# A change to a kernel

A Trainium2 kernel in raw Bass. Each change is traced through the code before it is run; then its result is given, and at the end why.

## The inputs

The reference program's inputs, by name, type and shape:

~~~text
x: float32 [50000, 128]
src: int32 [25000]
dst: int32 [25000]
edge_attr_128: float32 [25000, 128]
edge_type_8: int32 [25000]
edge_weight: float32 [25000]
L0_gnn_w1a: float32 [128, 64]
L0_gnn_b1a: float32 [64]
L0_gnn_w1b: float32 [64, 64]
L0_gnn_b1b: float32 [64]
L0_gnn_w2a: float32 [64, 256]
L0_gnn_b2a: float32 [256]
L0_gnn_w2b: float32 [256, 256]
L0_gnn_b2b: float32 [256]
L0_gnn_wl: float32 [256, 128]
L0_gnn_bl: float32 [128]
L1_gnn_bases: float32 [4, 128, 128]
L1_gnn_w_comp: float32 [8, 4]
L2_gnn_W: float32 [128, 128]
L2_gnn_bias: float32 [128]
L3_gnn_W: float32 [3, 128, 128]
L3_gnn_att_src: float32 [3, 128]
L3_gnn_att_dst: float32 [3, 128]
L3_gnn_W_e: float32 [3, 128, 128]
L3_gnn_att_edge: float32 [3, 128]
L3_gnn_bias: float32 [3, 128]
L3_gnn_ln_gamma: float32 [3, 128]
L3_gnn_ln_beta: float32 [3, 128]
~~~

## The kernel

This version passes the check below. Parts that the changes do not touch are left out, as marked.

~~~python
from contextlib import ExitStack
import numpy as np
import concourse.bass as bass
from concourse import mybir
F32 = mybir.dt.float32
I32 = mybir.dt.int32
BF16 = mybir.dt.bfloat16
ALU = mybir.AluOpType
ACT = mybir.ActivationFunctionType
AXX = mybir.AxisListType.X
N = 50000
E = 25000
D = 128
H = 64
CE = 127
G4 = 4
# ... lines 17 to 19 left out
AG = CHUNKS // G4
SLOTS = 128 * CHUNKS
GN = 128 * G4
DG = -(-N // GN)
NPAD = DG * GN
XW = D + 4
MW = D + 1
COPIES = 28
RE = 2 * CE
EPS = 1e-5
FAR = 1 << 17
BIG = 1e30
# ... lines 32 to 44 stand in the diff
    while n or a:
        w = None
        if own and len(plan) > 1:
            w = own.pop(0)
        elif pieces and at >= ready[pieces[0][0]]:
            w = pieces.pop(0)
# ... lines 51 to 57 stand in the diff
    return plan
def steps(eng, count, lag, step, first=1):
    full = (count - 1) // UN
# ... lines 61 to 65 left out
    for i in range(full * UN, count + lag):
        step(i // UN, i % UN)
def written_out(count, lag, step):
    for i in range(count + lag):
# ... lines 70 to 72 left out
def wait(eng, sem, value):
    if not isinstance(value, int) or value > 0:
        eng.wait_ge(sem, value)
class Chain:
    def __init__(self, eng, sem, per):
        self.eng, self.sem, self.per, self.j = eng, sem, per, per
# ... lines 79 to 85 left out
    def last(self, hold=None):
        if hold:
            hold(self.eng, (self.sem, self.n * self.per + self.j))
# ... lines 89 to 93 left out
class Net:
# ... lines 95 to 97 left out
    def scope(self, phase):
        ctx = ExitStack()
        nc = self.nc
        def sb(name, shape, dt=F32):
            return ctx.enter_context(nc.sbuf_tensor(f"{phase}_{name}", shape, dt))
        def ps(name, shape=(128, 512)):
            return ctx.enter_context(nc.psum_tensor(f"{phase}_{name}", list(shape), F32))
        sems = []
        def sem(name):
            sems.append(nc.alloc_semaphore(name=f"{phase}_{name}"))
            return sems[-1]
# ... lines 109 to 112 left out
        return ctx, sb, ps, sem
    def part(self, name):
        mem = ExitStack()
        nc = self.nc
        def sb(n, shape, dt=F32):
            return mem.enter_context(nc.sbuf_tensor(f"{name}_{n}", shape, dt))
        def ps(n, shape=(128, 512)):
            return mem.enter_context(nc.psum_tensor(f"{name}_{n}", list(shape), F32))
        return mem, sb, ps
    def allocate(self, ctx):
# ... lines 123 to 126 left out
        def sb(name, shape, dt=F32):
            return ctx.enter_context(nc.sbuf_tensor(name, shape, dt))
        def dram(name, rows, width, dt=F32):
            return nc.dram_tensor(name, (rows, width), dt, kind="Internal").ap()
        self.ident = sb("ident", [128, 128])
# ... lines 132 to 145 left out
        self.wx = sb("wx", [D, 3, XW])
        self.bet = sb("bet", [128, D]); self.wgam = sb("wgam", [D, D]); self.mean_col = sb("mean_col", [D, 1])
        self.cxt = sb("cxt", [D, 3]); self.ca = sb("ca", [128, 3])
        self.goes = sb("goes", [ROWP, 256]); self.pre = sb("pre", [ROWP, 256]); self.flag_goes = sb("flag_goes", [1, ROWP])
        self.eps = sb("eps", [128, 1])
# ... lines 151 to 153 left out
        self.th = [dram(f"t_gat{l}", SLOTS + NPAD, XW) for l in range(3)]
# ... lines 155 to 162 left out
    def allocate_early(self, ctx):
        nc = self.nc
        def sb(name, shape, dt=F32):
            return ctx.enter_context(nc.sbuf_tensor(name, shape, dt))
# ... lines 167 to 185 left out
        self.wg = sb("wg", [D, D])
# ... lines 187 to 189 left out
    def hold(self, eng, *waits):
        waits = [(sem, v if isinstance(v, int) else eng.to_reg(v)) for sem, v in waits]
        eng.wait_ge(self.begun, 1)
        for sem, value in waits:
            wait(eng, sem, value)
    def slots(self, t, k, u, lag=0):
        v = t[0:SLOTS, :].rearrange("(p c) f -> p c f", p=128)
        return v[:, bass.ds((UN * k + u - lag) * G4, G4), :]
    def nodes(self, t, k, u, lag=0, base=SLOTS):
        v = t[base:base + NPAD, :].rearrange("(g p j) f -> g p j f", p=128, j=G4)
        return v[bass.ds(UN * k + u - lag, 1), :, :, :].rearrange("g p j f -> p (g j) f")
    def weights_parts(self, sb, ps, sem):
# ... lines 202 to 208 left out
        p_t = ps("p_t"); p_w = ps("p_w"); p_c = ps("p_c"); p_x = ps("p_x"); mean2 = sb("mean2", [128, 6]); even = sem("even")
        loaded, ready, folded, turned, kept, made = (
            sem("w_loaded"), sem("ready"), sem("folded"), sem("w_turned"), sem("kept"), sem("made"))
# ... lines 212 to 245 left out
        def fill(pool):
            nc.gpsimd.memset(self.ident[:], 0.0).then_inc(ready, 1)
            nc.gpsimd.memset(ones[:], 1.0).then_inc(ready, 1)
            nc.gpsimd.memset(self.eps[:], EPS).then_inc(ready, 1)
            nc.gpsimd.memset(spread[:, 3, :], 0.0).then_inc(zeroed, 1)
            nc.gpsimd.memset(begin[:], 0.0).then_inc(self.begun, 1)
            pool.wait_ge(ready, 3)
            nc.gpsimd.affine_select(out=self.ident[:], in_=self.ident[:], compare_op=ALU.not_equal,
                                    fill=1.0, base=0, pattern=[[-1, 128]],
                                    channel_multiplier=1).then_inc(ready, 1)
            nc.gpsimd.iota(self.iota[:], pattern=[[1, 128]], base=0, channel_multiplier=0,
                           allow_small_or_imprecise_dtypes=True).then_inc(ready, 1)
        def fold(dve):
# ... lines 259 to 261 left out
            dve.wait_ge(ready, 5)
            for n, (w, v) in enumerate(((wraw, asr), (wraw, adr), (we, aer))):
                nc.vector.tensor_tensor(prod[:, n], w[:], v[:], ALU.mult).then_inc(folded, 1)
            nc.vector.memset(self.wx[:], 0.0).then_inc(folded, 1)
            nc.vector.memset(self.cx[:], 0.0).then_inc(folded, 1)
            dve.wait_ge(folded, 5)
            nc.vector.tensor_copy(self.wx[:, :, 0:D], wraw[:]).then_inc(folded, 1)
            nc.vector.tensor_reduce(self.wx[:, :, D], prod[:, 0], AXX, ALU.add).then_inc(folded, 1)
            nc.vector.tensor_reduce(self.wx[:, :, D + 2], prod[:, 1], AXX, ALU.add).then_inc(folded, 1)
# ... lines 271 to 276 left out
            nc.vector.tensor_copy(w2bt[:].rearrange("p a b -> p (a b)"), p_t[:]).then_inc(kept, 1)
            nc.vector.tensor_reduce(mean2[:, 0:1], p_x[:, 3 * D:4 * D], AXX, ALU.add).then_inc(even, 1)
# ... lines 279 to 283 left out
            nc.vector.tensor_scalar(self.wg[:], p_x[:, 3 * D:4 * D], mean2[:, 0:1], None, ALU.subtract).then_inc(kept, 1)
            nc.vector.tensor_scalar(self.bg[:], self.bg[:], mean2[:, 1:2], None, ALU.subtract).then_inc(even, 1)
            nc.vector.tensor_tensor(self.bases[:], self.bases[:], self.over(mean2[:, 2:6], D), ALU.subtract).then_inc(even, 1)
            nc.vector.memset(self.mean_col[:], 1.0 / D).then_inc(kept, 1)
            nc.vector.tensor_scalar(self.wgam[:], self.ident[:], -1.0 / D, gcol[:, 2:3], ALU.add, ALU.mult).then_inc(kept, 1)
# ... lines 289 to 291 left out
            nc.vector.tensor_copy(self.cx[:, 1:3, :], p_c[:, 0:2 * XW].rearrange("p (a b) -> p a b", a=2)).then_inc(kept, 1)
# ... lines 293 to 298 left out
            nc.vector.tensor_reduce(mean[:, 0, :], self.wx[:, :, 0:D], AXX, ALU.add).then_inc(kept, 1)
# ... lines 300 to 306 left out
            over = lambda n: mean[:, n, :].rearrange("p (l o) -> p l o", o=1).to_broadcast([128, 3, D])
# ... lines 308 to 337 left out
    def segments_parts(self, sb, ps, sem):
# ... lines 339 to 400 left out
        def find(dve):
# ... lines 402 to 418 left out
            at = lambda t: halves(t[:])[:, :, 1:128]
# ... lines 420 to 484 left out
    def phase_start(self):
        nc = self.nc
        ctx, sb, ps, sem = self.scope("st")
        with ctx:
            w_load, w_store, w_fill, w_fold, w_turn, ready = self.weights_parts(sb, ps, sem)
# ... lines 490 to 519 left out
    def ring_rows(self, rounds, group):
        if isinstance(group, int) and group == AG - 1:
            return 16 * (G4 * (rounds - 1) + len(self.filled(group)))
        return 16 * G4 * rounds
# ... lines 524 to 580 left out
    def norm_apply(self, out, rows, rs, nb, tiles=range(G4)):
        for j in tiles:
            last = self.nc.scalar.activation(out[:, j, :], rows[:, j, :], ACT.Identity,
                                             bias=nb[:, j:j + 1], scale=rs[:, j:j + 1])
# ... lines 585 to 587 left out
    def dense_part(self, block, sem, pool_program):
        nc, a = self.nc, self.a
        mem, sb, ps = self.part("de")
        with mem:
# ... lines 592 to 600 left out
            p_x, p_a, p_b, p_o = (ps(n) for n in ("p_x", "p_a", "p_b", "p_o"))
            p_c = ps("p_c", (128, 2, 512))
            p_h = ps("p_h", (128, 2, 512))
# ... lines 604 to 808 left out
    def select_group(self, m, k, u, lag, weight=None, tiles=range(G4)):
# ... lines 810 to 841 left out
        for w, sem in enumerate(sems):
# ... lines 843 to 848 left out
    def gin1_part(self, block, sem, xs, arrived, turned, taken):
        nc, a = self.nc, self.a
        mem, sb, ps = self.part("g1")
        with mem:
            fl = sb("fl", [128, UN, GN], BF16)
            at = sb("at", [D, 2, GN]); rt = sb("rt", [D, 2, GN]); ha = sb("ha", [H, GN]);
# ... lines 855 to 858 left out
            p_t = ps("p_t", (128, 2, 512)); p_x, p_r, p_a, p_b, p_h = (
                ps(n) for n in ("p_x", "p_r", "p_a", "p_b", "p_h"))
# ... lines 861 to 979 left out
                        nc.vector.tensor_tensor_scan(at[:, w], fl[:, v], p_t[:, w], first, ALU.mult, ALU.add).then_inc(s["dve_s"], 1)
# ... lines 981 to 1006 left out
    def phase_dense_gin1(self):
        nc = self.nc
        ctx, sb, ps, sem = self.scope("dg")
        with ctx:
            ring = sb("g_ring", [128, UN, G4, MW])
# ... lines 1012 to 1016 left out
    def phase_gin2(self):
        nc = self.nc
        ctx, sb, ps, sem = self.scope("g2")
        with ctx:
            ring = sb("ring", [128, UN, G4, H]); xd = sb("xd", [128, UN, G4, D]); fl = sb("fl", [128, UN, GN], BF16)
            at = sb("at", [H, 2, GN]); rt = sb("rt", [H, 2, GN])
# ... lines 1023 to 1025 left out
            p_t = ps("p_t", (128, 2, 512))
            p_c0, p_c1 = (ps(n) for n in ("p_c0", "p_c1")); p_o = ps("p_o", (128, 2, 512))
            garr = [sem(f"garr{u}") for u in range(UN)]
# ... lines 1029 to 1126 left out
            def _(act):
                def step(k, u):
                    i = UN * k + u
                    def rectify(t):
                        if live(k, u, 3, AG):
                            act.wait_ge(s["pe_c"], 2 * (i - 3) + t + 1)
                            wait(act, s["pe_o"], i - 4)
                            nc.scalar.activation(hh[:, (u - 3) % 2, t, :], (p_c0, p_c1)[t][:], ACT.Relu,
                                                 bias=self.b2a[:, t:t + 1]).then_inc(s["act_c"], 1)
# ... lines 1136 to 1157 left out
            def _(dve):
# ... lines 1159 to 1213 left out
                def step(k, u):
# ... lines 1215 to 1230 left out
                    if live(k, u, 1, AG):
# ... lines 1232 to 1240 left out
                        nc.vector.tensor_tensor_scan(at[:, w], fl[0:H, f], p_t[0:H, w], start, ALU.mult, ALU.add).then_inc(s["dve_s"], 1)
                    if live(k, u, 2, AG):
                        dve.wait_ge(s["dve_s"], i - 1)
                        wait(dve, s["pe_c"], 2 * (i - 3))
                        nc.vector.tensor_tensor(rt[:, u % 2], self.hidden(i - 2), at[:, u % 2], ALU.add).then_inc(s["dve_r"], 1)
# ... lines 1246 to 1258 left out
    def phase_rgcn(self):
        nc = self.nc
        ctx, sb, ps, sem = self.scope("rg")
        with ctx:
            ring = sb("ring", [128, UN, G4, D]); x1 = sb("x1", [128, UN, G4, D])
# ... lines 1264 to 1267 left out
            p_t = ps("p_t"); p_b = [ps(f"p_b{j}") for j in range(G4)]; p_s = [ps(f"p_s{w}") for w in range(2)]
            garr = [sem(f"garr{u}") for u in range(UN)]
# ... lines 1270 to 1298 left out
            def _(pe):
                def step(k, u):
# ... lines 1301 to 1319 left out
                    if live(k, u, 0, AG):
                        pe.wait_ge(garr[u], self.ring_rows(k + 1, i))
# ... lines 1322 to 1334 left out
            def _(act):
                def step(k, u):
# ... lines 1337 to 1375 left out
                    if live(k, u, 6, AG):
# ... lines 1377 to 1379 left out
                        nc.scalar.activation(sd[:, w], ss[:, w], ACT.Sqrt, bias=self.eps[:], scale=1.0 / D).then_inc(s["act_sd"], 1)
# ... lines 1381 to 1383 left out
                    if live(k, u, 0, AG):
                        act.wait_ge(s["pe_t"], i + 1)
                        wait(act, s["pe_b"], (i - 1) * G4)
                        nc.scalar.activation(gt[:, u % 2, :], p_t[:], ACT.Copy).then_inc(s["act_t"], 1)
                    norm((0, 1))
                    carry(3)
                    if live(k, u, 5, AG):
# ... lines 1391 to 1393 left out
                        nc.scalar.activation(sq[:, w % 2], r[:, w], ACT.Square).then_inc(s["act_sq"], 1)
# ... lines 1395 to 1398 left out
            def _(dve):
                parts = Chain(dve, sem("parts"), 4)
                def step(k, u):
# ... lines 1402 to 1433 left out
                    if live(k, u, 6, AG):
# ... lines 1435 to 1437 left out
                        nc.vector.reciprocal(rs[:, w], sd[:, w]).then_inc(s["dve_rs"], 1)
# ... lines 1439 to 1443 left out
                    if live(k, u, 8, AG):
# ... lines 1445 to 1448 left out
                        nc.vector.tensor_tensor(z[:, u % 2, 2:4, :], x2[:, w, 2:4, :], self.over(dis, D), ALU.mult).then_inc(s["dve_z"], 1)
# ... lines 1450 to 1455 left out
    def gat_rows(self, xt, p_h, layer, tiles=range(G4)):
# ... lines 1457 to 1460 left out
    def mean_squares(self, p_q, sq):
        for j in range(G4):
            last = self.nc.tensor.matmul(p_q[:, j:j + 1], sq[:, j * D:(j + 1) * D], self.mean_col[:], start=True, stop=True)
        return last
    def over(self, col, width):
        return col.rearrange("p (c o) -> p c o", o=1).to_broadcast([128, col.shape[1], width])
    def gat_rows_out(self, rows, p_h, inv=None, half=(0, 1)):
        for b in half:
# ... lines 1469 to 1471 left out
            else:
                last = self.nc.vector.tensor_tensor(rows[:, 2 * b:2 * b + 2, :], t, self.over(inv[:, 2 * b:2 * b + 2], XW), ALU.mult)
        return last
    def gat_att(self, rows, p_h, group, half=(0, 1)):
        for b in half:
            last = self.nc.vector.tensor_copy(self.att_s[:, bass.ds(group * G4 + 2 * b, 2), :],
                                              p_h[:, b, 0:2 * XW].rearrange("p (b f) -> p b f", b=2)[:, :, D:D + 3])
        return last
    def phase_gcn(self):
        nc = self.nc
        ctx, sb, ps, sem = self.scope("gc")
        with ctx:
            ring = sb("ring", [128, UN, G4, D]); x2 = sb("x2", [128, UN, G4, D]); fl = sb("fl", [128, UN, GN], BF16)
# ... lines 1485 to 1495 stand in the diff
            block = ctx.enter_context(nc.Block())
            @block.gpsimd
            def _(pool):
                for i in range(AG):
                    self.gather_group(pool, i, self.row4_i, self.t4, ring, D, garr, s["pe_t"])
            @block.sync
# ... lines 1502 to 1507 stand in the diff
                        sp.dma_start(fl[:, u], f).then_inc(arrivedf[u], 16)
                    if live(k, u, 1, AG):
                        w = (u - 1) % UN
                        wait(sp, s["dve_v"], i - 1 - UN + 1)
# ... lines 1512 to 1515 left out
                        sp.dma_start(self.slots(self.x3, k, u, 7), x3[:, w]).then_inc(outx[w], 16)
                    if live(k, u, 9, AG):
                        w = (u - 9) % 2
                        sp.wait_ge(s["act_h"], i - 8)
                        sp.dma_start(self.slots(self.th[0], k, u, 9), h0[:, w]).then_inc(outh[w], 16)
# ... lines 1521 to 1535 stand in the diff
                        for j in range(G4):
                            t = nc.tensor.transpose(p_x[:, j * D:(j + 1) * D], x3[:, (u - 7) % UN, j, :], self.ident[:])
# ... lines 1538 to 1552 stand in the diff
                def step(k, u):
                    i = UN * k + u
                    if live(k, u, 5, AG):
# ... lines 1556 to 1558 left out
                        nc.scalar.activation(sd[:, w], ss[:, w], ACT.Sqrt, bias=self.eps[:], scale=1.0 / D).then_inc(s["act_sd"], 1)
                    if live(k, u, 8, AG):
# ... lines 1561 to 1563 left out
                        for b in range(2):
                            last = nc.scalar.activation(h0[:, u % 2, 2 * b:2 * b + 2, :], p_h[:, b, 0:2 * XW].rearrange("p (b f) -> p b f", b=2), ACT.Copy)
                        last.then_inc(s["act_h"], 1)
                        act.wait_ge(s["act_h"], i - 7)
                        nc.scalar.activation(self.att_s[:, bass.ds((i - 8) * G4, G4), :], h0[:, u % 2, :, D:D + 3], ACT.Copy).then_inc(s["act_att"], 1)
                    if live(k, u, 7, AG):
                        act.wait_ge(s["pe_x"], i - 6)
                        wait(act, s["pe_h"], i - 7)
                        nc.scalar.activation(x3t[:], p_x[:], ACT.Copy).then_inc(s["act_x"], 1)
                    if live(k, u, 6, AG):
                        w = (u - 6) % UN
                        act.wait_ge(s["dve_rs"], i - 5)
                        self.stored(act, outx, k, u, 6)
                        wait(act, s["pe_x"], i - 6 - UN + 1)
                        for j in range(G4):
                            last = nc.scalar.activation(x3[:, w, j, :], v[:, w, j, :], ACT.Copy, scale=rs[:, w, j:j + 1])
                        last.then_inc(s["act_x3"], 1)
                    if live(k, u, 4, AG):
                        w = u % UN
# ... lines 1583 to 1588 stand in the diff
                def step(k, u):
                    i = UN * k + u
                    if live(k, u, 3, AG):
# ... lines 1592 to 1594 left out
                    if live(k, u, 3, AG):
                        w = (u - 3) % UN
                        dve.wait_ge(s["pe_g"], i - 2)
# ... lines 1598 to 1604 stand in the diff
                    if live(k, u, 1, AG):
                        f, w = (u - 1) % UN, (u - 1) % 2
                        dve.wait_ge(s["pe_t"], i)
                        dve.wait_ge(arrivedf[f], 16 * (k + (0 if u < 1 else 1)))
                        wait(dve, s["pe_g"], i - 2)
                        if isinstance(i, int) and i == 1:
                            start = 0.0
# ... lines 1612 to 1618 stand in the diff
                        wait(dve, s["act_x3"], i - 5 - UN + 1)
                        nc.vector.reciprocal(rs[:, w], sd[:, w]).then_inc(s["dve_rs"], 1)
                    if live(k, u, 4, AG):
                        w = u % UN
# ... lines 1623 to 1634 stand in the diff
            nh = sb("nh", [128, UN, G4, XW]); nnt = sb("nnt", [D, 2, GN]); nsq = sb("nsq", [D, 2, GN])
            nsd = sb("nsd", [128, 2, G4]); ninv = sb("ninv", [128, 2, G4])
            ah = sb("ah", [128, UN, G4, XW]); fl = sb("fl", [128, UN, GN], BF16)
            tt = sb("tt", [D, NT, GN]); ant = sb("ant", [D, 2, GN]); asq = sb("asq", [D, 2, GN])
# ... lines 1639 to 1647 left out
            p_nt, p_at, p_q, p_w = ps("p_nt"), ps("p_at"), ps("p_q"), ps("p_w")
            p_nh = ps("p_nh", (128, 2, 512)); p_ah = ps("p_ah", (128, 2, 512))
            narr = [sem(f"narr{u}") for u in range(UN)]; aarr = [sem(f"aarr{u}") for u in range(UN)]; farr = [sem(f"farr{u}") for u in range(UN)]
            nout = [sem(f"nout{u}") for u in range(3)]; aout = [sem(f"aout{u}") for u in range(3)]
            got = [sem(f"got{b}") for b in range(len(batches))]
# ... lines 1653 to 1659 left out
            else:
                nhn = sb("nhn", [128, 3, G4, XW]); ahn = sb("ahn", [128, 3, G4, XW])
            pe_nt, act_nt, act_nq, pe_nq, pe_nh, dve_ninv, dve_nhn = (
                sem(n) for n in ("pe_nt", "act_nt", "act_nq", "pe_nq", "pe_nh", "dve_ninv", "dve_nhn"))
# ... lines 1664 to 1669 left out
            idp = self.ident[0:ROWP, 0:ROWP]
            halves = lambda x: x.rearrange("q (p j) -> q j p", j=2)
# ... lines 1672 to 1685 stand in the diff
            items = [x for tick in made for x in tick]
            place = {x: k for k, x in enumerate(items)}
# ... lines 1688 to 1693 left out
            last_rows = (N - (DG - 1) * GN) // G4
            batch_of = lambda g: [b for b, (r0, r1) in enumerate(batches) if 2 * r0 <= g * G4 < 2 * r1][0]
            block = ctx.enter_context(nc.Block())
            @block.gpsimd
            def _(pool):
# ... lines 1699 to 1702 left out
                if last_layer:
# ... lines 1704 to 1710 left out
                                in_=x[:, k % XR, j, :], in_offset=None, bounds_check=N - 1,
                                oob_is_err=False).then_inc(xput[k % XR], 16)
# ... lines 1713 to 1725 stand in the diff
                    wait(sp, dve_as, g - UN + 1)
                    flags = self.flags[g * GN:(g + 1) * GN].rearrange("(o n) -> o n", o=1).to_broadcast([128, GN])
                    sp.dma_start(fl[:, g % UN], flags).then_inc(farr[g % UN], 16)
                def sums(i):
                    if i + 2 < AG:
                        load(i + 2)
                    if 0 <= i - 4 < AG and not last_layer:
                        g = i - 4
                        sp.wait_ge(dve_ahn, g + 1)
                        sp.dma_start(self.slots(self.th[layer + 1], 0, g), ahn[:, g % 3]).then_inc(aout[g % 3], 16)
# ... lines 1736 to 1742 left out
                def result(k):
                    kind, g = items[k]
                    if kind == "n":
# ... lines 1746 to 1748 left out
                        sp.dma_start(t, x[0:min(128, (N - g * GN) // G4), k % XR]).then_inc(xout[k % XR], 16)
# ... lines 1750 to 1759 left out
                for t, (n, a, w) in enumerate(plan):
                    if n is not None:
                        nodes(n)
                    if a is not None:
                        sums(a)
                    if last_layer:
                        for k in produced(t):
                            after_item(k)
                if last_layer:
                    for k in range(len(items), len(items) + 6):
                        after_item(k)
                    for u in range(XR):
                        k = max(k for k in range(len(items)) if k % XR == u)
                        wait(sp, xout[u], sent[k])
# ... lines 1774 to 1792 stand in the diff
                        self.mean_squares(p_q, nsq[:, g % 2]).then_inc(pe_nq, 1)
                        pe.wait_ge(act_nt, g + 1)
                        if last_layer:
                            wait(pe, dve_y, place["n", g - 2] + 1 if g >= 2 else 0)
                            for j in range(G4):
                                t = nc.tensor.matmul(p_nh[:, g % 2, j * D:(j + 1) * D], nnt[:, g % 2, j * D:(j + 1) * D], self.wgam[:],
                                                     start=True, stop=True)
                            t.then_inc(pe_nh, 1)
                        else:
                            wait(pe, dve_nhn, g)
                            self.gat_rows(nnt[:, g % 2], p_nh, layer + 1).then_inc(pe_nh, 1)
                def sums(i):
# ... lines 1805 to 1811 left out
                    if 0 <= i - 3 < AG:
# ... lines 1813 to 1815 left out
                        self.mean_squares(p_q, asq[:, g % 2]).then_inc(pe_aq, 1)
# ... lines 1817 to 1823 left out
                        else:
                            wait(pe, dve_ahn, g)
                            self.gat_rows(ant[:, g % 2], p_ah, layer + 1).then_inc(pe_ah, 1)
# ... lines 1827 to 1882 left out
                for n, a, w in plan:
                    if n is not None:
                        nodes(n)
                    if a is not None:
                        sums(a)
                    if w is not None:
                        if w[0] is None:
                            own_weights(w[1])
                        else:
                            weights(*w)
            @block.scalar
# ... lines 1894 to 1906 stand in the diff
                        nc.scalar.activation(nsd[:, g % 2], p_q[:, 0:G4], ACT.Sqrt, bias=self.eps[:]).then_inc(act_sd, 1)
                def sums(i):
# ... lines 1909 to 1915 left out
                    if 0 <= i - 2 < AG:
# ... lines 1917 to 1919 left out
                        nc.scalar.activation(ant[:, g % 2], tt[:, g % NT], ACT.Identity, bias=bias).then_inc(act_at, 1)
                        nc.scalar.activation(asq[:, g % 2], tt[:, g % NT], ACT.Square, bias=bias).then_inc(act_aq, 1)
                    if 0 <= i - 3 < AG:
# ... lines 1923 to 1925 left out
                        nc.scalar.activation(asd[:, g % 2], p_q[:, 0:G4], ACT.Sqrt, bias=self.eps[:]).then_inc(act_sd, 1)
# ... lines 1927 to 1938 left out
                def root(k):
                    act.wait_ge(dve_ss, k + 1)
                    wait(act, dve_inv2, k - XR + 1)
                    nc.scalar.activation(sd2[:, k % XR], ssy[:, k % XR], ACT.Sqrt, bias=self.eps[:], scale=1.0 / D).then_inc(act_sd2, 1)
# ... lines 1943 to 1948 left out
                def square(k):
                    act.wait_ge(dve_y, k + 1)
                    wait(act, dve_ss, k - 1)
                    nc.scalar.activation(sqy[:, k % 2], x[:, k % XR], ACT.Square).then_inc(act_qy, 1)
                def after_item(k):
                    for lag, work in ((1, square), (3, root), (5, result)):
                        if 0 <= k - lag < len(items):
                            work(k - lag)
# ... lines 1957 to 1963 stand in the diff
                        if last_layer and 0 <= a - 3 < AG:
                            after_item(place["a", a - 3])
                    if w is not None and w[0] is not None:
                        weights(*w)
                if last_layer:
# ... lines 1969 to 1971 left out
            def _(dve):
# ... lines 1973 to 1986 left out
                def result(k):
# ... lines 1988 to 1990 left out
                    nc.vector.reciprocal(inv2[:, u], sd2[:, u]).then_inc(dve_inv2, 1)
                    if items[k][0] == "n":
                        dve.wait_ge(dve_inv2, k + 1)
                        nc.vector.tensor_tensor(x[:, u, 2:4, :], x[:, u, 2:4, :], self.over(inv2[:, u, 2:4], D), ALU.mult).then_inc(dve_res, 1)
                def row_sum(k):
                    dve.wait_ge(act_qy, k + 1)
# ... lines 1997 to 2003 stand in the diff
                            wait(dve, dve_y, place["n", g - 2] + 1 if g >= 2 else 0)
                            nc.vector.reciprocal(ninv[:, g % 2], nsd[:, g % 2]).then_inc(dve_ninv, 1)
                            dve.wait_ge(pe_nh, g + 1)
                            dve.wait_ge(dve_ninv, g + 1)
                            row_update(place["n", g], p_nh[:, g % 2], ninv[:, g % 2])
                            return
                        wait(dve, dve_nhn, g - 1)
                        nc.vector.reciprocal(ninv[:, g % 2], nsd[:, g % 2]).then_inc(dve_ninv, 1)
                        dve.wait_ge(pe_nh, g + 1)
                        wait(dve, nout[g % 3], 16 * (g // 3))
                        dve.wait_ge(dve_ninv, g + 1)
                        self.gat_rows_out(nhn[:, g % 3], p_nh, ninv[:, g % 2]).then_inc(dve_nhn, 1)
                def sums(i):
                    if 0 <= i - 1 < AG:
# ... lines 2018 to 2031 left out
                        nc.vector.tensor_tensor_scan(tt[:, g % NT], fl[:, g % UN], p_at[:], first, ALU.mult, ALU.add).then_inc(dve_as, 1)
# ... lines 2033 to 2040 left out
                    if 0 <= i - 3 < AG:
                        g = i - 3
                        dve.wait_ge(act_sd, roots["a", g])
                        if last_layer:
                            wait(dve, dve_y, place["a", g - 2] + 1 if g >= 2 else 0)
                            nc.vector.reciprocal(ainv[:, g % 2], asd[:, g % 2]).then_inc(dve_ainv, 1)
# ... lines 2047 to 2051 left out
                        nc.vector.reciprocal(ainv[:, g % 2], asd[:, g % 2]).then_inc(dve_ainv, 1)
# ... lines 2053 to 2057 left out
                def own_weights(part):
                    if part == 0:
# ... lines 2060 to 2072 left out
                        nc.vector.tensor_tensor(own[:], own[:], self.deg[:, :, 1 + layer], ALU.add).then_inc(dve_k, 1)
# ... lines 2074 to 2087 left out
                    if part == 3:
# ... lines 2089 to 2092 left out
                        nc.vector.scalar_tensor_tensor(out=base[:], in0=fill[:], scalar=self.ca[0:ROWP, layer:layer + 1],
                                                       in1=self.edge_t[:, layer], op0=ALU.add, op1=ALU.add).then_inc(dve_k, 1)
# ... lines 2095 to 2172 left out
                def after_item(k):
                    for lag, work in ((2, row_sum), (4, result)):
                        if 0 <= k - lag < len(items):
                            work(k - lag)
                for t, (n, a, w) in enumerate(plan):
                    if w is not None:
                        if w[0] is None:
                            own_weights(w[1])
                        else:
# ... lines 2182 to 2188 stand in the diff
                        if last_layer and 0 <= a - 3 < AG:
                            after_item(place["a", a - 3])
                if last_layer:
                    for k in range(len(items), len(items) + 4):
                        after_item(k)
def resnorm_gnn(nc, args, out):
    net = Net(nc, args, out)
    with ExitStack() as ctx:
        net.allocate(ctx)
        with ExitStack() as early:
            net.allocate_early(early)
# ... lines 2200 to 2204 left out
        for layer in range(3):
# ... lines 2206 to 2235 left out
~~~

## The check

Each version is built for the chip and then run in the instruction-level simulator with its race detector on. The run must end, and the outputs must be finite and agree with the reference within bounds. A version can fail by a data race, a semaphore race, a deadlock, NaN or inf, wrong values, a read of memory that it has not written, or a refusal by the build. The simulator fills memory that was never written with NaN and refuses most reads of bytes that still belong to an earlier tile.

## Change 1, to the kernel above

~~~diff
--- before.py
+++ after.py
@@ -32,13 +32,14 @@
 UN = 4
 FIRST = 24
 EVERY = 5
+EARLY = 24
 XR = 10
 BATCHES = ((0, 32), (32, 64), (64, ROWP))
 LAST_BATCHES = ((0, ROWP),)
 PLAN = BATCHES, (96, 190, 290), 2.6, 2.6
 LAST_PLAN = LAST_BATCHES, (280,), 3.4, 5.0
-def gat_plan(batches, ready, node_time, sum_time):
-    n, a = list(range(DG + 4)), list(range(AG + 6))
+def gat_plan(batches, ready, node_time, sum_time, groups=DG):
+    n, a = list(range(groups + 4)), list(range(AG + 6))
     pieces = [(b, part) for b in range(len(batches)) for part in range(9 if b else 8)]
     own = [(None, part) for part in range(4)]
     plan, at, open_to = [], 0.0, 0
@@ -51,7 +52,7 @@
         i = a.pop(0) if a and (a[0] < open_to or open_to == AG) else None
         plan.append((n.pop(0) if n else None, i, w))
         at += node_time * (plan[-1][0] is not None) + sum_time * (i is not None)
-        if not n and i is None:
+        if pieces and not n and i is None:
             at = max(at, ready[pieces[0][0]])
         if w is not None and w[1] == (8 if w[0] else 7):
             open_to = 2 * batches[w[0]][1] // G4
@@ -1485,11 +1486,19 @@
             at = sb("at", [D, 2, GN]); v = sb("v", [128, UN, G4, D]); sq = sb("sq", [128, 2, G4, D])
             x3 = sb("x3", [128, UN, G4, D]); x3t = sb("x3t", [D, GN]); h0 = sb("h0", [128, 2, G4, XW])
             ss = sb("ss", [128, UN, G4]); sd = sb("sd", [128, UN, G4]); rs = sb("rs", [128, UN, G4])
-            p_t = ps("p_t", (128, 2, 512)); p_g = ps("p_g", (128, 2, 512)); p_x = ps("p_x"); p_h = ps("p_h", (128, 2, 512))
+            nh = sb("nh", [128, G4, XW]); nnt = sb("nnt", [D, GN]); nsq = sb("nsq", [D, GN])
+            nsd = sb("nsd", [128, G4]); ninv = sb("ninv", [128, G4]); nhn = sb("nhn", [128, G4, XW])
+            p_nt, p_n, p_q = ps("p_nt"), ps("p_n"), ps("p_q")
+            p_t = ps("p_t"); p_g = ps("p_g"); p_x = ps("p_x"); p_h = ps("p_h", (128, 2, 512))
             garr = [sem(f"garr{u}") for u in range(UN)]
             arrived = [sem(f"arrived{u}") for u in range(UN)]
             arrivedf = [sem(f"arrivedf{u}") for u in range(UN)]
             outx = [sem(f"outx_{u}") for u in range(UN)]; outh = [sem(f"outh_{u}") for u in range(2)]
+            narr, nout = sem("narr"), sem("nout")
+            pe_nt, act_nt, act_nq, pe_nq, act_nsd, dve_ninv, pe_n, dve_n = (
+                sem(n) for n in ("pe_nt", "act_nt", "act_nq", "pe_nq", "act_nsd", "dve_ninv", "pe_n", "dve_n"))
+            pairs = p_n[:, 0:2 * XW].rearrange("p (j f) -> p j f", j=2)
+            early = lambda i, lag: [(i - lag) // 2] if i >= lag and (i - lag) % 2 == 0 and (i - lag) // 2 < EARLY else []
             names = ("pe_t", "dve_s", "pe_g", "dve_b", "dve_v", "act_sq", "dve_ss", "act_sd", "dve_rs", "act_x3",
                      "pe_x", "act_x", "pe_h", "act_h", "act_att")
             s = {n: sem(n) for n in names}
@@ -1502,6 +1511,12 @@
             def _(sp):
                 def step(k, u):
                     i = UN * k + u
+                    for g in early(i, 7):
+                        sp.wait_ge(dve_n, 2 * g + 2)
+                        sp.dma_start(self.nodes(self.th[1], 0, g), nhn[:]).then_inc(nout, 16)
+                    for g in early(i, 1):
+                        wait(sp, pe_nt, g)
+                        sp.dma_start(nh[:], self.nodes(self.th[0], 0, g)).then_inc(narr, 16)
                     if live(k, u, 0, AG):
                         wait(sp, s["dve_s"], i - UN + 1)
                         f = self.flags[bass.ds(i * GN, GN)].rearrange("(o n) -> o n", o=1).to_broadcast([128, GN])
@@ -1521,15 +1536,20 @@
                 written_out(AG, 9, step)
                 self.all_stored(sp, outx, AG)
                 self.all_stored(sp, outh, AG)
+                sp.wait_ge(nout, 16 * EARLY)
             @block.tensor
             def _(pe):
+                def early_rows(tiles):
+                    for j in tiles:
+                        t = nc.tensor.matmul(p_n[:, (j % 2) * XW:(j % 2 + 1) * XW], nnt[:, j * D:(j + 1) * D], self.wx[:, 1, :], start=True, stop=True)
+                    return t
                 def step(k, u):
                     i = UN * k + u
                     if live(k, u, 1, AG):
                         f, w = (u - 1) % UN, (u - 1) % 2
-                        self.hold(pe, (garr[f], self.ring_rows(k + (0 if u < 1 else 1), i - 1)), (s["dve_s"], i - 2))
+                        self.hold(pe, (garr[f], self.ring_rows(k + (0 if u < 1 else 1), i - 1)), (s["dve_s"], i - 1))
                         for j in range(G4):
-                            t = nc.tensor.transpose(p_t[:, w, j * D:(j + 1) * D], ring[:, f, j, :], self.ident[:])
+                            t = nc.tensor.transpose(p_t[:, j * D:(j + 1) * D], ring[:, f, j, :], self.ident[:])
                         t.then_inc(s["pe_t"], 1)
                     if live(k, u, 7, AG):
                         self.hold(pe, (s["act_x3"], i - 6), (s["act_x"], i - 7))
@@ -1538,15 +1558,31 @@
                         t.then_inc(s["pe_x"], 1)
                     if live(k, u, 2, AG):
                         pe.wait_ge(s["dve_s"], i - 1)
-                        wait(pe, s["dve_v"], i - 3)
+                        wait(pe, s["dve_v"], i - 2)
                         for j in range(G4):
-                            t = nc.tensor.matmul(p_g[:, u % 2, j * D:(j + 1) * D], at[:, u % 2, j * D:(j + 1) * D], self.wg[:],
+                            t = nc.tensor.matmul(p_g[:, j * D:(j + 1) * D], at[:, u % 2, j * D:(j + 1) * D], self.wg[:],
                                                  start=True, stop=True)
                         t.then_inc(s["pe_g"], 1)
                     if live(k, u, 7, AG):
                         pe.wait_ge(s["act_x"], i - 6)
                         wait(pe, s["act_h"], i - 7)
                         self.gat_rows(x3t, p_h, 0).then_inc(s["pe_h"], 1)
+                    for g in early(i, 3):
+                        pe.wait_ge(act_nq, g + 1)
+                        wait(pe, act_nsd, g)
+                        self.mean_squares(p_q, nsq).then_inc(pe_nq, 1)
+                        pe.wait_ge(act_nt, g + 1)
+                        wait(pe, dve_n, 2 * g)
+                        early_rows((0, 1)).then_inc(pe_n, 1)
+                    for g in early(i, 5):
+                        pe.wait_ge(dve_n, 2 * g + 1)
+                        early_rows((2, 3)).then_inc(pe_n, 1)
+                    for g in early(i, 2):
+                        pe.wait_ge(narr, 16 * (g + 1))
+                        wait(pe, act_nq, g)
+                        for j in range(G4):
+                            t = nc.tensor.transpose(p_nt[:, j * D:(j + 1) * D], nh[:, j, 0:D], self.ident[:])
+                        t.then_inc(pe_nt, 1)
                 written_out(AG, 7, step)
             @block.scalar
             def _(act):
@@ -1583,6 +1619,15 @@
                         act.wait_ge(s["dve_v"], i - 3)
                         wait(act, s["dve_ss"], i - 5)
                         nc.scalar.activation(sq[:, u % 2], v[:, w], ACT.Square).then_inc(s["act_sq"], 1)
+                    for g in early(i, 4):
+                        act.wait_ge(pe_nq, g + 1)
+                        wait(act, dve_ninv, g)
+                        nc.scalar.activation(nsd[:], p_q[:, 0:G4], ACT.Sqrt, bias=self.eps[:]).then_inc(act_nsd, 1)
+                    for g in early(i, 3):
+                        act.wait_ge(pe_nt, g + 1)
+                        wait(act, pe_n, 2 * g)
+                        nc.scalar.activation(nnt[:], p_nt[:], ACT.Identity, bias=self.cxt[:, 0:1]).then_inc(act_nt, 1)
+                        nc.scalar.activation(nsq[:], p_nt[:], ACT.Square, bias=self.cxt[:, 0:1]).then_inc(act_nq, 1)
                 written_out(AG, 8, step)
             @block.vector
             def _(dve):
@@ -1598,7 +1643,7 @@
                         wait(dve, s["act_x3"], i - 3 - UN + 1)
                         self.hold(dve, (s["dve_b"], i - 2))
                         for j in range(G4):
-                            last = nc.vector.scalar_tensor_tensor(out=v[:, w, j, :], in0=p_g[:, w % 2, j * D:(j + 1) * D],
+                            last = nc.vector.scalar_tensor_tensor(out=v[:, w, j, :], in0=p_g[:, j * D:(j + 1) * D],
                                                                   scalar=self.dis[:, bass.ds((i - 3) * G4 + j, 1)],
                                                                   in1=x2[:, w, j, :], op0=ALU.mult, op1=ALU.add)
                         last.then_inc(s["dve_v"], 1)
@@ -1612,7 +1657,7 @@
                         else:
                             self.hold(dve, (s["dve_s"], i - 1))
                             start = at[:, u % 2, GN - 1:GN]
-                        nc.vector.tensor_tensor_scan(at[:, w], fl[:, f], p_t[:, w], start, ALU.mult, ALU.add).then_inc(s["dve_s"], 1)
+                        nc.vector.tensor_tensor_scan(at[:, w], fl[:, f], p_t[:], start, ALU.mult, ALU.add).then_inc(s["dve_s"], 1)
                     if live(k, u, 5, AG):
                         w = (u - 5) % UN
                         dve.wait_ge(s["act_sd"], i - 4)
@@ -1623,12 +1668,25 @@
                         dve.wait_ge(s["act_sq"], i - 3)
                         wait(dve, s["act_sd"], i - 4 - UN + 1)
                         nc.vector.tensor_reduce(ss[:, w], sq[:, u % 2], AXX, ALU.add).then_inc(s["dve_ss"], 1)
+                    for g in early(i, 5):
+                        dve.wait_ge(act_nsd, g + 1)
+                        wait(dve, dve_n, 2 * g)
+                        nc.vector.reciprocal(ninv[:], nsd[:]).then_inc(dve_ninv, 1)
+                        dve.wait_ge(pe_n, 2 * g + 1)
+                        wait(dve, nout, 16 * g)
+                        dve.wait_ge(dve_ninv, g + 1)
+                        nc.vector.tensor_tensor(nhn[:, 0:2, :], pairs, self.over(ninv[:, 0:2], XW), ALU.mult).then_inc(dve_n, 1)
+                    for g in early(i, 6):
+                        dve.wait_ge(pe_n, 2 * g + 2)
+                        nc.vector.tensor_tensor(nhn[:, 2:4, :], pairs, self.over(ninv[:, 2:4], XW), ALU.mult).then_inc(dve_n, 1)
                 written_out(AG, 5, step)
     def phase_gat(self, layer):
         nc = self.nc
         last_layer = layer == 2
         batches = LAST_BATCHES if last_layer else BATCHES
-        plan = gat_plan(*LAST_PLAN) if last_layer else gat_plan(*PLAN)
+        early = EARLY if layer == 0 else 0
+        ND = DG - early
+        plan = gat_plan(*(LAST_PLAN if last_layer else PLAN), ND)
         NT = 2 if last_layer else 3
         ctx, sb, ps, sem = self.scope(f"t{layer}")
         with ctx:
@@ -1672,14 +1730,14 @@
             msg = lambda c: self.msgs[:, c, 0:D]
             roots = {}
             for n, a, w in plan:
-                if n is not None and 0 <= n - 2 < DG:
+                if n is not None and 0 <= n - 2 < ND:
                     roots["n", n - 2] = len(roots) + 1
                 if a is not None and 0 <= a - 3 < AG:
                     roots["a", a - 3] = len(roots) + 1
             made = []
             for n, a, w in plan:
                 made.append([])
-                if n is not None and 0 <= n - 2 < DG:
+                if n is not None and 0 <= n - 2 < ND:
                     made[-1].append(("n", n - 2))
                 if a is not None and 0 <= a - 3 < AG:
                     made[-1].append(("a", a - 3))
@@ -1713,13 +1771,13 @@
             @block.sync
             def _(sp):
                 def nodes(i):
-                    if i < DG:
+                    if i < ND:
                         wait(sp, pe_nt, i - UN + 1)
-                        sp.dma_start(nh[:, i % UN], self.nodes(self.th[layer], 0, i)).then_inc(narr[i % UN], 16)
-                    if 0 <= i - 4 < DG and not last_layer:
+                        sp.dma_start(nh[:, i % UN], self.nodes(self.th[layer], 0, early + i)).then_inc(narr[i % UN], 16)
+                    if 0 <= i - 4 < ND and not last_layer:
                         g = i - 4
                         sp.wait_ge(dve_nhn, g + 1)
-                        sp.dma_start(self.nodes(self.th[layer + 1], 0, g), nhn[:, g % 3]).then_inc(nout[g % 3], 16)
+                        sp.dma_start(self.nodes(self.th[layer + 1], 0, early + g), nhn[:, g % 3]).then_inc(nout[g % 3], 16)
                 def load(g):
                     wait(sp, dve_aw, g - UN + 1)
                     sp.dma_start(ah[:, g % UN], self.slots(self.th[layer], 0, g)).then_inc(aarr[g % UN], 16)
@@ -1774,19 +1832,19 @@
                         wait(sp, xput[u], put[k])
                 else:
                     for u in range(3):
-                        sp.wait_ge(nout[u], 16 * ((DG - u + 2) // 3))
+                        sp.wait_ge(nout[u], 16 * ((ND - u + 2) // 3))
                         sp.wait_ge(aout[u], 16 * ((AG - u + 2) // 3))
             @block.tensor
             def _(pe):
                 def nodes(i):
-                    if 0 <= i - 1 < DG:
+                    if 0 <= i - 1 < ND:
                         g = i - 1
                         pe.wait_ge(narr[g % UN], 16 * (g // UN + 1))
                         wait(pe, act_nq, g)
                         for j in range(G4):
                             t = nc.tensor.transpose(p_nt[:, j * D:(j + 1) * D], nh[:, g % UN, j, 0:D], self.ident[:])
                         t.then_inc(pe_nt, 1)
-                    if 0 <= i - 2 < DG:
+                    if 0 <= i - 2 < ND:
                         g = i - 2
                         pe.wait_ge(act_nq, g + 1)
                         wait(pe, act_sd, roots["n", g] - 1)
@@ -1894,13 +1952,13 @@
             def _(act):
                 bias = self.cxt[:, layer:layer + 1]
                 def nodes(i):
-                    if 0 <= i - 1 < DG:
+                    if 0 <= i - 1 < ND:
                         g = i - 1
                         act.wait_ge(pe_nt, g + 1)
                         wait(act, pe_nh, g - 1)
                         nc.scalar.activation(nnt[:, g % 2], p_nt[:], ACT.Identity, bias=bias).then_inc(act_nt, 1)
                         nc.scalar.activation(nsq[:, g % 2], p_nt[:], ACT.Square, bias=bias).then_inc(act_nq, 1)
-                    if 0 <= i - 2 < DG:
+                    if 0 <= i - 2 < ND:
                         g = i - 2
                         act.wait_ge(pe_nq, g + 1)
                         wait(act, dve_ninv, g - 1)
@@ -1957,7 +2015,7 @@
                 for t, (n, a, w) in enumerate(plan):
                     if n is not None:
                         nodes(n)
-                        if last_layer and 0 <= n - 2 < DG:
+                        if last_layer and 0 <= n - 2 < ND:
                             after_item(place["n", n - 2])
                     if a is not None:
                         sums(a)
@@ -1997,7 +2055,7 @@
                     wait(dve, act_sd2, k - XR + 1)
                     nc.vector.tensor_reduce(ssy[:, k % XR], sqy[:, k % 2], AXX, ALU.add).then_inc(dve_ss, 1)
                 def nodes(i):
-                    if 0 <= i - 2 < DG:
+                    if 0 <= i - 2 < ND:
                         g = i - 2
                         dve.wait_ge(act_sd, roots["n", g])
                         if last_layer:
@@ -2182,7 +2240,7 @@
                             weights(*w)
                     if n is not None:
                         nodes(n)
-                        if last_layer and 0 <= n - 2 < DG:
+                        if last_layer and 0 <= n - 2 < ND:
                             after_item(place["n", n - 2])
                     if a is not None:
                         sums(a)
~~~

### Trace

1. Hunks in order.
 - Constants and `gat_plan`: `EARLY = 24`, a `groups` argument, and a guard `if pieces and not n and i is None`.
 - `phase_gcn` storage: adds SBUF `nh, nnt, nsq, nsd, ninv, nhn` and PSUM `p_nt, p_n, p_q`. `p_t` and `p_g` shrink from two banks to one each. Ten semaphores, `pairs` and the lambda `early` are added.
 - SP: store of `nhn` at lag 7, load of `nh` at lag 1, final wait on `nout`.
 - PE: `early_rows`, tighter waits for single-bank `p_t` and `p_g`, then early blocks at lags 3, 5 and 2, in that order.
 - Act: early blocks at lag 4, then lag 3.
 - DVE: single-bank indices, then early blocks at lags 5 and 6.
 - `phase_gat`: `ND = DG - early` replaces `DG` in the node loops, and node indices are shifted by `early`.

2. `gat_plan`. DG = ceil(50000/512) = 98, so ND = 74 in layer 0 and 98 elsewhere. `gat_plan(*(LAST_PLAN if last_layer else PLAN), ND)` passes five positional arguments, and `groups` is the fifth. Could the guard loop for ever once `pieces` is empty? The last piece of a batch sets `open_to = 2 * batches[w[0]][1] // G4`. For the last batch that is 2·ROWP//4; the line defining ROWP is left out. If it equals AG, `a` drains on the next trip. No fault shows in the printed lines.

3. `phase_gat` with ND = 74. Node index `early + i` reaches 24 + 73 = 97 = DG − 1. The final waits `(ND - u + 2) // 3` give 25, 25 and 24; groups 0..73 split by modulo 3 into 25, 25 and 24. `roots` is rebuilt from the same plan, so the shared `p_q` ordering follows the new interleaving. This closes.

4. PSUM banks in `phase_gcn`. Now: `p_nt`, `p_n`, `p_q`, `p_t`, `p_g`, `p_x` at one each and `p_h` at two, eight in all. The Trainium skill's PSUM page gives eight banks of 2 KiB per partition, so they fit exactly. `p_n` uses 2·132·4 = 1056 bytes of its bank. New SBUF per partition is 2112 + 2048 + 2048 + 16 + 16 + 2112 = 8352 bytes; the total cannot be formed because the persistent allocations are left out.

5. Single-bank `p_t`. At step i PE transposes group i−1 after `dve_s >= i - 1`, meaning the scan of group i−2 has finished. DVE scans group i−1 after `pe_t >= i`. Trip i = 5: PE needs four scans, and the fourth (group 3) comes at DVE step 4. Ordered, and without a cycle.

6. Single-bank `p_g`. At step i PE writes group i−2 after `dve_v >= i - 2`, which is group i−3 consumed at DVE step i. That DVE block is first in its step and waits `pe_g >= i - 2`, reached at PE step i−1. At i = 5: `dve_v >= 3` needs DVE step 5, lag 3, which needs `pe_g >= 3` from PE step 4. This also closes; the scan in DVE step 5 needs `pe_t >= 5`, which PE issues before this wait.

7. Trip counts for early work. g = 23 at lag 7 needs i = 53 on SP. DVE runs `written_out(AG, 5, step)` and needs i = 52. Chunks number at least ceil(25000/127) = 197, so with all edges covered AG is at least 49, and DVE reaches at least 53. The formula for CHUNKS is left out, but this bound is enough.

8. Early pipeline, g = 0. SP step 1 loads `nh` (`narr` 16). PE step 2, lag 2, transposes to `p_nt`, `pe_nt` = 1. Act step 3, lag 3: `wait(act, pe_n, 0)` is skipped, and `nnt` and `nsq` are written, `act_nt` = `act_nq` = 1. PE step 3, lag 3: `act_nq >= 1` holds, mean squares give `pe_nq` = 1, and `early_rows((0, 1))` gives `pe_n` = 1. Act step 4 takes the root, `act_nsd` = 1. DVE step 5 forms `ninv` and writes the first half of `nhn`, `dve_n` = 1. The second half of group 0 is assigned to PE step 5 (lag 5).

9. Early pipeline, g = 1, while group 0's second half is pending. SP step 3 loads g = 1 after `pe_nt >= 1`. PE step 4, lag 2, waits `narr >= 32` and `act_nq >= 1`, transposes, and `pe_nt` = 2. At i = 5, `early(5, 3)` is [1] and `early(5, 5)` is [0]. Both PE blocks run in this step, in code order: lag 3 for g = 1 first, then lag 5 for g = 0.

10. Question: can the lag 3 block at PE step 5 complete before the lag 5 block has run?
 - PE opens lag 3 with `pe.wait_ge(act_nq, g + 1)`, that is `act_nq >= 2`.
 - The second `act_nq` increment is on Act step 5, lag 3, g = 1. In front of it stands `wait(act, pe_n, 2 * g)`, that is `pe_n >= 2`.
 - `pe_n` is incremented only by `early_rows((0, 1))` and `early_rows((2, 3))`. It stands at 1 after step 3. The next increment ahead in PE order is the lag 3 block's own `early_rows((0, 1))`, behind the blocked wait; the one the design needs, `early_rows((2, 3))` for g = 0, comes after that again.
 - So PE waits for Act, and Act waits for an instruction later in PE's own stream.

11. Could anything break the ring? The waits sit in PE's single program order. The Trainium skill's TensorE page lets the queue pull weight loads ahead of matmuls in flight, while matmuls themselves start and complete in program order; it gives no passing of a sequencer wait. No other engine increments `pe_n` or `act_nq`. A second closed ring stands in the same block: `wait(pe, dve_n, 2 * g)` asks `dve_n >= 2`, whose increment at DVE step 6 waits `pe_n >= 2`, again the later `early_rows((2, 3))`. Removing either wait alone would leave the other ring.

12. Remaining places. The `nh` refill waits on `pe_nt`, the `nhn` overwrite on `nout >= 16 * g`, and SP waits for all 24 stores. The new operands are legal by kind: DVE reads one PSUM input (`pairs`) with an SBUF factor, and matmul outputs stay in one bank. The writers of `cxt` and of the th[0] node rows are in left-out lines. Before i = 5 no unordered access appears in the printed lines.

13. Weighing. The ring of step 10 is met on every schedule at step 5 of `phase_gcn`, from values fixed by the code: PE needs `act_nq` = 2, Act needs `pe_n` = 2, and `pe_n` stays at 1. The other checked places either close or depend on lines not printed. The expected failure is a deadlock in `phase_gcn`.

Verdict before the run: it deadlocks (chance of passing: 3 in 100).

### Result

The version deadlocked.

~~~text
DeadlockException: Deadlock detected!
simulate(): machine quiescent with 12 timeline(s) still parked — deadlock:
  Core 0: PE waits for ACT, ACT waits for PE.
  The program has branches, so an instruction said to be still to come may never run.
  Core 0: PE is stuck at I-19375 (EventSemaphore, just before kernel.py:1464): gc_act_nq (Sem125) is 1 and must be >= 2. ACT I-21063 (Activation, kernel.py:1630) would add 1, but comes 1 instruction after I-21062, where ACT is stuck; 22 more instructions would add to it.
  Core 0: ACT is stuck at I-21062 (Activation, kernel.py:1629): gc_pe_n (Sem129) is 1 and must be >= 2. PE I-19383 (Matmult, kernel.py:1544) would add 1, but comes 7 instructions after I-19375, where PE is stuck; 46 more instructions would add to it.
  Core 0: SP is stuck at I-18826 (DMACopy, kernel.py:1516): gc_dve_n (Se
~~~

## Trying a fix

Step 10 found this fault: PE at I-19375 has `gc_act_nq` 1 and needs 2; ACT at I-21062 has `gc_pe_n` 1 and needs 2. A repair must also open step 11's ring, so the first half moves to `early(i, 4)`. The SP line is cut.

~~~diff
--- before.py
+++ after.py
@@ -1568,5 +1568,5 @@
                         wait(pe, s["act_h"], i - 7)
                         self.gat_rows(x3t, p_h, 0).then_inc(s["pe_h"], 1)
-                    for g in early(i, 3):
+                    for g in early(i, 4):
                         pe.wait_ge(act_nq, g + 1)
                         wait(pe, act_nsd, g)
~~~

PE now runs `early_rows((2, 3))` of group 0 in step 5 and the first half of group 1 in step 6, after that step's `pe_t`, so DVE step 6 can raise `dve_n` to 2. Swapping the blocks alone would leave DVE's scan waiting for PE step 6. Act's lag 4 root meets `pe_nq` of the same step, before PE's wait on `dve_n`. The unprinted SBUF total and the shorter layer 0 plan remain risks. Chance of passing: 88 in 100.

The patched version passed the check.

The run confirms that a lag of 4 for PE's first half opens both rings; the patched version was not run on a chip. It cures the fault: the blocks run in another order and every guard stays. It gives up a step of slack, since PE's mean squares and first half now share a step with Act's root. An untested place is to swap PE's two blocks and run DVE's `early(i, 6)` at lag 5.

## Why change 1 failed

The rule is from the code: an in-order stream cannot pass its own wait, so whatever feeds a wait may not stand behind it, in that stream or through another. Before the change `phase_gcn` had no node work, and `phase_gat` makes all the rows of a node group in one PE block, from an `nnt` of two slots. A chip would hang too: the Trainium skill's hang page lists unsatisfiable semaphore waits as a cause.

The trace in hindsight. The forecast of the trace was right, by the true cause, and step 10 decided it. Step 11's second ring, through `wait(pe, dve_n, 2 * g)`, is real in the printed code, though the message names only the first; the patched version keeps that wait and issues it one step later. False, harmlessly: step 6, "That DVE block is first in its step"; another `if live(k, u, 3, AG)` block stands before it. Also inexact, and harmless: step 2, "`a` drains on the next trip"; `a.pop(0)` takes one item a trip, so `a` drains over the trips that follow. Step 7 assumed that every edge has a slot because CHUNKS is left out; step 2 left ROWP open, step 4 the SBUF total, and step 12 the writers of `cxt` and the th[0] node rows. The pass of the patched version shows no failure from these in the simulator.

To carry over. When work is split into lagged blocks over reused buffers, list each engine's blocks in program order for the first step where two items overlap, and check that every wait, for data or for a free buffer, is fed by an instruction that does not stand behind it, in its own stream or through another engine's.
